# Pool queue: order and throttling of the row scatters of the next phase against the y gathers of the current phase

A Trainium2 kernel in raw Bass, reviewed for correctness before it was run.

## The reference

~~~python
import numpy as np
import jax
import jax.numpy as jnp
def _softmax(x, axis=-1):
    return jax.nn.softmax(x, axis=axis)
def _gelu(x):
    return jax.nn.gelu(x, approximate=True)
def _silu(x):
    return jax.nn.silu(x)
def _sigmoid(x):
    return jax.nn.sigmoid(x)
def _layernorm(x, axis=-1, eps=1e-05):
    m = jnp.mean(x, axis=axis, keepdims=True)
    v = jnp.var(x, axis=axis, keepdims=True)
    return (x - m) / jnp.sqrt(v + eps)
def _scatter_add(tgt, idx, src, axis=0):
    return tgt.at[idx].add(src)
def _segment_sum(src, seg, n):
    return jax.ops.segment_sum(src, seg, n)
kernel_name = 'mk_conv_preact_d2_conv_nchw1024_r4_456f6f'
def setup_inputs(seed: int=0):
    np.random.seed(seed)
    _w = jnp.asarray
    def _rec_inputs():
        import jax
        import jax.numpy as jnp
        _gk = jax.random.key(seed)
        x = -7.109e-05 + 0.9999 * jax.random.normal(jax.random.fold_in(_gk, 1), (16, 256, 32, 32), jnp.float32)
        return x
    x = _rec_inputs()
    def _L0_conv_setup():
        import jax, jax.numpy as jnp
        import numpy as np
        key = jax.random.key(seed)
        ks = jax.random.split(key, 7)
        B, C, H, W = (16, 256, 32, 32)
        E, R = (8, 16)
        return {'x': jax.random.normal(ks[0], (B, C, H, W), dtype=jnp.float32), 'W1': jax.random.normal(ks[1], (E, R, C), dtype=jnp.float32) * 0.03, 'b1': jax.random.normal(ks[2], (E, R), dtype=jnp.float32) * 0.01, 'W2': jax.random.normal(ks[3], (E, C, R), dtype=jnp.float32) * 0.03, 'b2': jax.random.normal(ks[4], (E, C), dtype=jnp.float32) * 0.01, 'Wg': jax.random.normal(ks[5], (E, C), dtype=jnp.float32) * 0.03, 'bg': jax.random.normal(ks[6], (E,), dtype=jnp.float32) * 0.01}
    _L0_conv_all = _L0_conv_setup()
    _L0_conv_in = {k: v for k, v in _L0_conv_all.items() if k in ('W1', 'b1', 'W2', 'b2', 'Wg', 'bg')}
    del _L0_conv_all
    def _L1_conv_setup():
        import jax, jax.numpy as jnp
        import numpy as np
        from jax import lax
        C1 = 256
        C2 = 256
        D_STATE = 8
        HEADS = 2
        D_INNER = 256
        D_HEAD = D_INNER // HEADS
        def _mobius_perm(mobius, H, W):
            ys, xs = jnp.meshgrid(jnp.linspace(-1.0, 1.0, H), jnp.linspace(-1.0, 1.0, W), indexing='ij')
            z = (xs + 1j * ys).reshape(-1).astype(jnp.complex64)
            perms = []
            for h in range(mobius.shape[0]):
                a, b, c, d = (mobius[h, 0], mobius[h, 1], mobius[h, 2], mobius[h, 3])
                s = jnp.sqrt(jnp.clip(jnp.abs(a * d - b * c), 0.001))
                a, b, c, d = (a / s, b / s, c / s, d / s)
                w = (a * z + b) / (c * z + d + 1e-06)
                score = jnp.real(w) + 1.3 * jnp.imag(w)
                perms.append(jnp.argsort(score))
            return jnp.stack(perms, 0)
        def _gather_last(v, idx):
            return jnp.take_along_axis(v, jnp.broadcast_to(idx, v.shape[:-1] + (idx.shape[-1],)), axis=-1)
        def _selective_scan(x, dt, A, Bt, Ct, D):
            Bsz, Hh, Dh, N = x.shape
            S = A.shape[-1]
            dA = jnp.exp(dt[:, :, None, :] * A[None, :, :, None])
            dB = dt[:, :, None, :] * Bt
            def step(h, inp):
                dA_t, dB_t, x_t, C_t = inp
                h = dA_t[:, :, None, :] * h + dB_t[:, :, None, :] * x_t[..., None]
                y_t = jnp.einsum('bhds,bhs->bhd', h, C_t)
                return (h, y_t)
            h0 = jnp.zeros((Bsz, Hh, Dh, S), x.dtype)
            inputs = (jnp.moveaxis(dA, -1, 0), jnp.moveaxis(dB, -1, 0), jnp.moveaxis(x, -1, 0), jnp.moveaxis(Ct, -1, 0))
            _, ys = lax.scan(step, h0, inputs)
            return jnp.moveaxis(ys, 0, -1) + D[None, :, None, None] * x
        key = jax.random.key(seed)
        ks = jax.random.split(key, 8)
        S = D_STATE
        x = jax.random.normal(ks[0], (8, C1, 32, 32), jnp.float32)
        in_proj_w = jax.random.normal(ks[1], (3 * D_INNER, C1), jnp.float32) / np.sqrt(C1)
        in_proj_b = jnp.zeros((3 * D_INNER,), jnp.float32)
        dw_w = jax.random.normal(ks[2], (D_INNER, 1, 3), jnp.float32) / np.sqrt(3.0)
        dw_b = jnp.zeros((D_INNER,), jnp.float32)
        dbc_w = jax.random.normal(ks[3], (HEADS * (1 + 2 * S), D_INNER), jnp.float32) / np.sqrt(D_INNER)
        dbc_b = jnp.zeros((HEADS * (1 + 2 * S),), jnp.float32)
        A_log = jnp.log(jnp.tile(jnp.arange(1, S + 1, dtype=jnp.float32), (HEADS, 1)))
        Dparam = jnp.ones((HEADS,), jnp.float32)
        mobius = jnp.tile(jnp.array([[1.0, 0.0, 0.0, 1.0]], jnp.float32), (HEADS, 1)) + 0.05 * jax.random.normal(ks[4], (HEADS, 4), jnp.float32)
        out_proj_w = jax.random.normal(ks[5], (C2, D_INNER), jnp.float32) / np.sqrt(D_INNER)
        out_proj_b = jnp.zeros((C2,), jnp.float32)
        return dict(x=x, in_proj_w=in_proj_w, in_proj_b=in_proj_b, dw_w=dw_w, dw_b=dw_b, dbc_w=dbc_w, dbc_b=dbc_b, A_log=A_log, Dparam=Dparam, mobius=mobius, out_proj_w=out_proj_w, out_proj_b=out_proj_b)
    _L1_conv_all = _L1_conv_setup()
    _L1_conv_in = {k: v for k, v in _L1_conv_all.items() if k in ('in_proj_w', 'in_proj_b', 'dw_w', 'dw_b', 'dbc_w', 'dbc_b', 'A_log', 'Dparam', 'mobius', 'out_proj_w', 'out_proj_b')}
    del _L1_conv_all
    return {'x': x, 'L0_conv_W1': _L0_conv_in['W1'], 'L0_conv_b1': _L0_conv_in['b1'], 'L0_conv_W2': _L0_conv_in['W2'], 'L0_conv_b2': _L0_conv_in['b2'], 'L0_conv_Wg': _L0_conv_in['Wg'], 'L0_conv_bg': _L0_conv_in['bg'], 'L1_conv_in_proj_w': _L1_conv_in['in_proj_w'], 'L1_conv_in_proj_b': _L1_conv_in['in_proj_b'], 'L1_conv_dw_w': _L1_conv_in['dw_w'], 'L1_conv_dw_b': _L1_conv_in['dw_b'], 'L1_conv_dbc_w': _L1_conv_in['dbc_w'], 'L1_conv_dbc_b': _L1_conv_in['dbc_b'], 'L1_conv_A_log': _L1_conv_in['A_log'], 'L1_conv_Dparam': _L1_conv_in['Dparam'], 'L1_conv_mobius': _L1_conv_in['mobius'], 'L1_conv_out_proj_w': _L1_conv_in['out_proj_w'], 'L1_conv_out_proj_b': _L1_conv_in['out_proj_b']}
def reference(x, L0_conv_W1, L0_conv_b1, L0_conv_W2, L0_conv_b2, L0_conv_Wg, L0_conv_bg, L1_conv_in_proj_w, L1_conv_in_proj_b, L1_conv_dw_w, L1_conv_dw_b, L1_conv_dbc_w, L1_conv_dbc_b, L1_conv_A_log, L1_conv_Dparam, L1_conv_mobius, L1_conv_out_proj_w, L1_conv_out_proj_b):
    import jax
    import jax.numpy as jnp
    def _L0_conv_ref(x, W1, b1, W2, b2, Wg, bg):
        import jax, jax.numpy as jnp
        import numpy as np
        y = jnp.mean(x, axis=(2, 3))
        gate = jax.nn.softmax(y @ Wg.T + bg, axis=1)
        h = jax.nn.relu(jnp.einsum('bc,erc->ber', y, W1) + b1)
        s = jnp.einsum('ber,ecr->bec', h, W2) + b2
        scale = jax.nn.sigmoid(jnp.einsum('bec,be->bc', s, gate))
        return x * scale[:, :, None, None]
    def _L1_conv_ref(x, in_proj_w, in_proj_b, dw_w, dw_b, dbc_w, dbc_b, A_log, Dparam, mobius, out_proj_w, out_proj_b):
        import jax, jax.numpy as jnp
        import numpy as np
        from jax import lax
        C1 = 256
        C2 = 256
        D_STATE = 8
        HEADS = 2
        D_INNER = 256
        D_HEAD = D_INNER // HEADS
        def _mobius_perm(mobius, H, W):
            ys, xs = jnp.meshgrid(jnp.linspace(-1.0, 1.0, H), jnp.linspace(-1.0, 1.0, W), indexing='ij')
            z = (xs + 1j * ys).reshape(-1).astype(jnp.complex64)
            perms = []
            for h in range(mobius.shape[0]):
                a, b, c, d = (mobius[h, 0], mobius[h, 1], mobius[h, 2], mobius[h, 3])
                s = jnp.sqrt(jnp.clip(jnp.abs(a * d - b * c), 0.001))
                a, b, c, d = (a / s, b / s, c / s, d / s)
                w = (a * z + b) / (c * z + d + 1e-06)
                score = jnp.real(w) + 1.3 * jnp.imag(w)
                perms.append(jnp.argsort(score))
            return jnp.stack(perms, 0)
        def _gather_last(v, idx):
            return jnp.take_along_axis(v, jnp.broadcast_to(idx, v.shape[:-1] + (idx.shape[-1],)), axis=-1)
        def _selective_scan(x, dt, A, Bt, Ct, D):
            Bsz, Hh, Dh, N = x.shape
            S = A.shape[-1]
            dA = jnp.exp(dt[:, :, None, :] * A[None, :, :, None])
            dB = dt[:, :, None, :] * Bt
            def step(h, inp):
                dA_t, dB_t, x_t, C_t = inp
                h = dA_t[:, :, None, :] * h + dB_t[:, :, None, :] * x_t[..., None]
                y_t = jnp.einsum('bhds,bhs->bhd', h, C_t)
                return (h, y_t)
            h0 = jnp.zeros((Bsz, Hh, Dh, S), x.dtype)
            inputs = (jnp.moveaxis(dA, -1, 0), jnp.moveaxis(dB, -1, 0), jnp.moveaxis(x, -1, 0), jnp.moveaxis(Ct, -1, 0))
            _, ys = lax.scan(step, h0, inputs)
            return jnp.moveaxis(ys, 0, -1) + D[None, :, None, None] * x
        Bsz, _, H, W = x.shape
        N = H * W
        heads, S = A_log.shape
        d_inner = dw_w.shape[0]
        d_head = d_inner // heads
        xz = jax.nn.silu(jnp.einsum('oc,bchw->bohw', in_proj_w, x) + in_proj_b[None, :, None, None])
        x_ssm, res, gate = jnp.split(xz, 3, axis=1)
        xf = x_ssm.reshape(Bsz, d_inner, N)
        xf = lax.conv_general_dilated(xf, dw_w, (1,), [(1, 1)], dimension_numbers=('NCH', 'OIH', 'NCH'), feature_group_count=d_inner) + dw_b[None, :, None]
        xf = jax.nn.silu(xf)
        x_h = xf.reshape(Bsz, heads, d_head, N)
        perm = _mobius_perm(mobius, H, W)
        x_h = _gather_last(x_h, perm[None, :, None, :])
        dbc = (jnp.einsum('oc,bcn->bon', dbc_w, xf) + dbc_b[None, :, None]).reshape(Bsz, heads, 1 + 2 * S, N)
        dt = jax.nn.softplus(dbc[:, :, 0])
        B_t = dbc[:, :, 1:1 + S]
        C_t = dbc[:, :, 1 + S:]
        dt = _gather_last(dt, perm[None, :, :])
        B_t = _gather_last(B_t, perm[None, :, None, :])
        C_t = _gather_last(C_t, perm[None, :, None, :])
        A = -jnp.exp(A_log)
        y_h = _selective_scan(x_h, dt, A, B_t, C_t, Dparam)
        inv = jnp.argsort(perm, axis=-1)
        y_h = _gather_last(y_h, inv[None, :, None, :])
        y = y_h.reshape(Bsz, d_inner, H, W)
        y = y * jax.nn.silu(gate) + res
        return jax.nn.silu(jnp.einsum('oc,bchw->bohw', out_proj_w, y) + out_proj_b[None, :, None, None])
    def _gn(v, G=32, eps=1e-05):
        B_, C_, H_, W_ = v.shape
        g = v.reshape(B_, G, C_ // G, H_, W_)
        m = jnp.mean(g, axis=(2, 3, 4), keepdims=True)
        s = jnp.var(g, axis=(2, 3, 4), keepdims=True)
        return ((g - m) / jnp.sqrt(s + eps)).reshape(v.shape)
    def _ln_c(v, eps=1e-06):
        m = jnp.mean(v, axis=1, keepdims=True)
        s = jnp.var(v, axis=1, keepdims=True)
        return (v - m) / jnp.sqrt(s + eps)
    def _ln_t(v, eps=1e-05):
        m = jnp.mean(v, axis=-1, keepdims=True)
        s = jnp.var(v, axis=-1, keepdims=True)
        return (v - m) / jnp.sqrt(s + eps)
    def _to_tokens(v):
        B_, C_, H_, W_ = v.shape
        return v.reshape(B_, C_, H_ * W_).transpose(0, 2, 1)
    def _from_tokens(t, like):
        B_, C_, H_, W_ = like.shape
        return t.transpose(0, 2, 1).reshape(B_, C_, H_, W_)
    x = x + _L0_conv_ref(_gn(x), L0_conv_W1, L0_conv_b1, L0_conv_W2, L0_conv_b2, L0_conv_Wg, L0_conv_bg)
    x = x + _L1_conv_ref(_gn(x), L1_conv_in_proj_w, L1_conv_in_proj_b, L1_conv_dw_w, L1_conv_dw_b, L1_conv_dbc_w, L1_conv_dbc_b, L1_conv_A_log, L1_conv_Dparam, L1_conv_mobius, L1_conv_out_proj_w, L1_conv_out_proj_b)
    return x
_drawn_inputs = setup_inputs
def setup_inputs(seed=0):
    import zlib
    import numpy as np
    out = dict(_drawn_inputs(seed))
    spreads = {'L1_conv_in_proj_b': (0.0, 0.311),
     'L1_conv_dw_b': (0.0, 0.8),
     'L1_conv_dbc_b': (0.0, 0.8),
     'L1_conv_Dparam': (1.0, 0.6),
     'L1_conv_out_proj_b': (0.0, 0.1)}
    factors = {'L0_conv_W1': 64.0,
     'L0_conv_b1': 64.0,
     'L0_conv_W2': 64.0,
     'L0_conv_b2': 64.0,
     'L0_conv_Wg': 64.0,
     'L0_conv_bg': 64.0,
     'L1_conv_A_log': 8.0,
     'L1_conv_mobius': 8.0}
    for name, (base, spread) in spreads.items():
        noise = np.random.default_rng([zlib.crc32(name.encode()), seed]).standard_normal(out[name].shape)
        drawn = base * np.exp(spread * noise) if base else spread * noise
        out[name] = jnp.asarray(drawn.astype(out[name].dtype))
    for name, factor in factors.items():
        out[name] = (out[name] * factor).astype(out[name].dtype)
    return out
~~~

## The kernel before

This version passed the check below.

Parts that the change does not touch are left out, as marked.

~~~python
import numpy as np
from contextlib import ExitStack
import concourse.bass as bass
from concourse import mybir
F32 = mybir.dt.float32
U32 = mybir.dt.uint32
ALU = mybir.AluOpType
ACT = mybir.ActivationFunctionType
AX = mybir.AxisListType
P = 128
B, C, IMG = 16, 256, 32
N = IMG * IMG
CT = C // P
H, S = 2, 8
E, R = 8, 16
NB = 2
PH = B // NB
NT = N // P
L = 16
CPT = P // L
NC = N // L
K1 = 1 + 2 * S
ROW = NB * (P + K1)
XROW = NB * (P + S + 1)
CROW = NB * (1 + S)
Q = NB * NT
HALF = 512
EPS = 1e-5
SEG, CUM = 0, Q * L
EEW = CUM + Q
ARG, BETWEEN, CTURN = EEW, EEW + 2 * Q, EEW + 3 * Q
D_CHUNK, D_UPTO, D_BLOCK, D_W = 0, NT, 2 * NT, 3 * NT
CONST_WIDTHS = dict(ident=P, after=P, upto=P, ones=P, fromstart=L, chunk=CPT, causal=P // 2, diag=L, gridcol=2 * NT,
                    block=P, behind=P, earlier=CPT, again=H * Q, own=NT, carry=P,
                    before=P, group=P)
SETUP_ONLY = ("before", "group")
CONST_AT = {}
# ... lines 38 to 41 left out
SETUP_W = sum(CONST_WIDTHS[_name] for _name in SETUP_ONLY)
CONST_W = _at - SETUP_W
PRM_P, PRM_S, PRM_B, PRM_BIAS, PRM_W = 0, 2, 4, 6, 12
GROUPS = ((0, 2 * NB), (2 * NB, B - 2 * NB))
# ... lines 46 to 65 left out
def build(nc, x_d, w1g_d, b1g_d, w2_d, b2_d, inw_d, inb_d, dww_d, dwb_d, dbcw_d, dbcb_d, alog_d,
          alogt_d, dpar_d, mob_d, outw_d, outb_d, const_d, out_d):
    with ExitStack() as ctx:
        def sb(name, width, dt=F32):
            return ctx.enter_context(nc.sbuf_tensor(name, [P, width], dt))
        def sem(name):
            return ctx.enter_context(nc.semaphore(name))
# ... lines 73 to 76 left out
        xt_d = nc.dram_tensor("xt_scratch", [H * N, ROW], F32)
        yt_d = nc.dram_tensor("yt_scratch", [H * N, NB * P], F32)
        cd_d = nc.dram_tensor("cd_scratch", [H * N, S * NB], F32)
        HK = H * K1
        XB = 3
# ... lines 82 to 112 left out
        W_OFF = S * EEW
        HQ = H * Q
        DO, DN, UPTO = (k * HQ for k in (10, 11, 12))
        U = CT * B
        W1G, B1G, W2, B2 = 0, 272, 408, 664
        BN, A_SUM, A_SQ, MEAN, SQ, T, SQR = 2048, 2432, 2448, 2464, 2496, 2528, 2560
        VAR, MG, TMP, SC, RSTD, A_, B_, HID = 2688, 2720, 2752, 2784, 2816, 2848, 2880, 2912
        GROUP_AT = 3200
        STAGED = (xb[0], xb[1], xb[2], gt, big, xp, gt, big)
        BY_ACT = 4
        TIES, LATER, BASE, RANK = 16, 32, 48, 64
        ROW_TILES = 4
        INB, DWW, DWB, OUTB, DBCB, ANEG, DPAR, MOB, ANEGT = 0, 6, 12, 14, 16, 50, 66, 68, 84
        pj = [ctx.enter_context(nc.psum_tensor(f"pj{i}", [P, HALF], F32)) for i in range(4)]
        tp = [ctx.enter_context(nc.psum_tensor(f"tp{i}", [P, HALF], F32)) for i in range(2)]
        sg = ctx.enter_context(nc.psum_tensor("sg", [P, HALF], F32))
        st = ctx.enter_context(nc.psum_tensor("st", [P, HALF], F32))
# ... lines 130 to 138 left out
        out_stored = [[sem(f"out_stored{par}{b}") for b in range(NB)] for par in range(XB)]
        rows_scattered = sem("rows_scattered")
        x_rows_in = [sem(f"x_rows_in{h}") for h in range(H)]
        dbc_rows_in = sem("dbc_rows_in")
# ... lines 143 to 145 left out
        y_gathered = [sem(f"y_gathered{h}") for h in range(H)]
        staged_in = [[sem(f"staged_in{i}{b}") for b in range(NB)] for i in range(XB, PH)]
        proj_in = sem("proj_in")
        scores_ready = sem("scores_ready")
# ... lines 150 to 157 left out
        pool_set = sem("pool_set")
        mob_v = sem("mob_v")
        chain_v = sem("chain_v")
        chain_p = sem("chain_p")
        chain_a = sem("chain_a")
        stats_done = sem("stats_done")
        stats_done_a = sem("stats_done_a")
        setup_v = sem("setup_v")
        setup_a = sem("setup_a")
        params_ready = sem("params_ready")
        ranks_ready = sem("ranks_ready")
        pcur_ready = sem("pcur_ready")
        x_scaled = sem("x_scaled")
        a_full, a_drained = sem("a_full"), sem("a_drained")
        g_full, g_drained = sem("g_full"), sem("g_drained")
        e_full, e_drained = sem("e_full"), sem("e_drained")
        o_full, o_drained = sem("o_full"), sem("o_drained")
        r_drained = sem("r_drained")
        x_full, x_drained = sem("x_full"), sem("x_drained")
        r_full = sem("r_full")
        c_full = sem("c_full")
        y_full, y_drained = sem("y_full"), sem("y_drained")
        stage_ready = sem("stage_ready")
        conv_step = [sem(f"conv_step{ct}") for ct in range(CT)]
        xf_ready = sem("xf_ready")
        sp_v = sem("sp_v")
        sp_a = sem("sp_a")
        r_ready = sem("r_ready")
        sg_full = sem("sg_full")
        ee_ready = sem("ee_ready")
        w_ready = sem("w_ready")
        bc_step = sem("bc_step")
        bblk_ready = sem("bblk_ready")
        cblk_ready = sem("cblk_ready")
        m_step = sem("m_step")
        mblk_ready = sem("mblk_ready")
        st_full = sem("st_full")
        scan_step = sem("scan_step")
        carry_ready = sem("carry_ready")
        carry_full = sem("carry_full")
        states_ready = sem("states_ready")
        g_ready = sem("g_ready")
        z_ready = sem("z_ready")
        out_ready = sem("out_ready")
        pool_passed = sem("pool_passed")
        A_U, R_U, G_U, E_U, O_U = NB * 4, H * NB * 2, NB * 4, NB * 4, NB * 4
        X_U, Y_U = NB * NT, NB * H * 2
        BIAS_TILES = NT // 2
        BIAS_U = 1 + NT // BIAS_TILES
        def wait(eng, semaphore, value):
            if isinstance(value, int) and value <= 0:
                return
            eng.wait_ge(semaphore, value)
        def first(i):
            return isinstance(i, int) and i == 0
        def last_phase(i):
            return isinstance(i, int) and i == PH - 1
        def ends_next(i):
            return isinstance(i, int) and i >= PH - 2
        def residual_at(i):
            return stage if last_phase(i) else rs
        def x_loads(i):
            return 16 * (1 + i // XB)
        def x_landed(i, b):
            return x_in[i][b] if i < XB else staged_in[i - XB][b]
        def staged(i, b, ct, off=0, n=N):
            return v(STAGED[i], (b * CT + ct) * N + off, (1, n))
        def comparison(h, j, off, n):
            if j < ROW_TILES:
                tensor, at = ((crow, 2 * N), (mblk, 0))[h]
                at += sum(N - k * P for k in range(j)) // 2
                off -= j * P
            else:
                tensor, at = (bblk, cblk)[h], (j - ROW_TILES) * (N - ROW_TILES * P) // 2
                off -= ROW_TILES * P
            return v(tensor, at + off // 2, (1, n // 2)).bitcast(mybir.dt.bfloat16)
        def x_view(par, b, ct, off=0, n=N):
            return v(xb[par], (b * CT + ct) * N + off, (1, n))
        x_dram = x_d.rearrange("b (t p) n -> p b t n", p=P)
        out_dram = out_d.rearrange("b (t p) n -> p b t n", p=P)
        block = ctx.enter_context(nc.Block())
        @block.sync
        def _(sp):
            def load_x(i, par, b):
                at = i * NB + b
                sp.dma_start(v(xb[par], b * CT * N, (CT * N, 1), (N, CT), (1, N)), x_dram[:, at:at + 1]).then_inc(x_in[par][b], 16)
            def load_for_statistics(i):
                for b in range(NB):
                    if i < XB:
                        load_x(i, i, b)
                    else:
                        at = i * NB + b
                        sp.dma_start(v(STAGED[i], b * CT * N, (N, CT), (1, N)), x_dram[:, at]).then_inc(staged_in[i - XB][b], 16)
            sp.dma_start(v(small, MOB, (1, 8)), bass.AP(mob_d.tensor, 0, [[0, P], [1, 8]])).then_inc(grid_in, 16)
            sp.dma_start(cst[:, :], const_d[:, P:CONST_W]).then_inc(grid_in, 16)
            sp.dma_start(v(dw, HK, (1, P)), const_d[:, 0:P]).then_inc(grid_in, 16)
            load_for_statistics(0)
            load_for_statistics(1)
            sp.dma_start(v(inw, 0, (3 * C, CT), (1, 3 * C)), inw_d).then_inc(proj_in, 16)
            for ct in range(CT):
                sp.dma_start(v(dw, (1 - ct) * (HK + P), (1, HK)), dbcw_d[:, ct]).then_inc(proj_in, 16)
            load_for_statistics(2)
            load_for_statistics(3)
            sp.dma_start(v(outw, 0, (C, CT), (1, C)), outw_d).then_inc(proj_in, 16)
            load_for_statistics(4)
            load_for_statistics(5)
            for i in (6, 7):
                sp.wait_ge(stats_done, i - 2)
                sp.wait_ge(stats_done_a, min(i - 2, BY_ACT) * NB)
                load_for_statistics(i)
            def store_c(i):
                sp.wait_ge(rows_scattered, 256 * (i + 1))
                sp.dma_start(bass.AP(cd_d, 0, [[S * NB, P], [P * S * NB, H * NT], [1, S * NB]]),
                             bass.AP(xt_d, NB * (P + 1 + S), [[ROW, P], [P * ROW, H * NT], [1, S * NB]])).then_inc(c_stored, 16)
            def load_rows(i):
                if first(i):
                    sp.wait_ge(stats_done, 6)
                else:
                    sp.wait_ge(r_full, 2 * H * i)
                sp.dma_start(v(cn, 0, (CROW, H * NT), (1, CROW)),
                             bass.AP(xt_d, NB * (P + S), [[ROW, P], [P * ROW, H * NT], [1, CROW]])).then_inc(dbc_rows_in, 16)
                def by_places(h, off, width):
                    return (v(xp, h * NT * XROW + off, (XROW, NT), (1, width)),
                            bass.AP(xt_d, h * N * ROW + off, [[NT * ROW, P], [ROW, NT], [1, width]]))
                for h in range(H):
                    sp.dma_start(*by_places(h, NB * P, NB * (S + 1))).then_inc(dbc_rows_in, 16)
                for h in range(H):
                    sp.dma_start(*by_places(h, 0, NB * P)).then_inc(x_rows_in[h], 16)
            def load_c(i):
                sp.wait_ge(c_stored, 16 * (i + 1))
                if not first(i):
                    sp.wait_ge(y_full, i * Y_U)
                run = NT * L * S * NB
                for h in range(H):
                    sp.dma_start(v(crow, h * run, (1, run)), bass.AP(cd_d, h * CPT * run, [[run, CPT], [0, L], [1, run]])).then_inc(crow_in[h], 16)
            def store_y(i, h):
                sp.wait_ge(r_drained, i * R_U + (h + 1) * 4)
                for b, p0, parts, to in ((0, 0, P, 0), (1, 0, P // 2, P // 2), (1, P // 2, P // 2, 0)):
                    sp.dma_start(bass.AP(yt_d, (h * N + to * NT) * NB * P + b * P, [[NT * NB * P, parts], [NB * P, NT], [1, P]]),
                                 v(rs, h * NT * NB * P + b * P, (NB * P, NT), (1, P), parts=parts, p0=p0)).then_inc(y_stored[h], 16)
            def store_out(i, b):
                sp.wait_ge(out_ready, (i * NB + b + 1) * CT)
                at = i * NB + b
                sp.dma_start(out_dram[:, at:at + 1], v(xb[i % XB], b * CT * N, (CT * N, 1), (N, CT), (1, N))).then_inc(out_stored[i % XB][b], 16)
            def cycle(i):
                if 0 < i < PH - 2:
                    for b in range(NB):
                        sp.wait_ge(out_stored[(i - 1) % XB][b], 16 * ((i - 1) // XB + 1))
                        load_x(i + 2, (i + 2) % XB, b)
                for h in range(H):
                    store_y(i, h)
                if i < PH - 1:
                    store_c(i + 1)
                    load_rows(i + 1)
                    load_c(i + 1)
                for b in range(NB):
                    store_out(i, b)
            store_c(0)
            load_rows(0)
            load_c(0)
            for i in range(PH):
                cycle(i)
            for i in range(PH - XB, PH):
                for b in range(NB):
                    sp.wait_ge(out_stored[i % XB][b], 16 * (i // XB + 1))
        @block.gpsimd
        def _(pool):
            def hold(semaphore, value):
                if isinstance(value, int) and value <= 0:
                    return
                pool.wait_ge(semaphore, value)
                pool.sem_inc(pool_passed, 1)
            def scale_x(i, images=range(NB)):
                if i < NB:
                    hold(scales_ready, 1)
                else:
                    hold(pcur_ready, i + 1)
                par = i % XB
                for b in images:
                    hold(x_in[par][b], x_loads(i))
                    params = v(pcur, (par * NB + b) * PRM_W, (1, PRM_W))
                    for ct in range(CT):
                        last = nc.gpsimd.tensor_scalar(x_view(par, b, ct), x_view(par, b, ct),
                                                       params[:, PRM_P + ct:PRM_P + ct + 1],
                                                       params[:, PRM_B + ct:PRM_B + ct + 1], ALU.mult, ALU.add)
                    last.then_inc(x_scaled, 1)
            def scatter(i):
                for nt in range(NT):
                    if nt % BIAS_TILES == 0:
                        hold(stage_ready, i * BIAS_U + 2 + nt // BIAS_TILES)
                    if nt == 0:
                        hold(dbc_rows_in, 16 * (1 + H) * i)
                        for h in range(H):
                            hold(x_rows_in[h], 16 * i)
                        hold(c_stored, 16 * i)
                    for h in range(H):
                        k = h * NT + nt
                        pool.indirect_dma_start(
                            out=xt_d.ap(), out_offset=bass.IndirectOffsetOnAxis(ap=idx[:, k:k + 1], axis=0),
                            in_=v(stage, (nt * H + h) * ROW, (1, ROW)), in_offset=None).then_inc(rows_scattered, 16)
            def scattered(i):
                hold(rows_scattered, 256 * (i + 1))
            def gather(i, h):
                hold(y_stored[h], 48 * (i + 1))
                if h == 0:
                    hold(w_ready, H * (i + 1))
                for nt in range(NT):
                    k = h * NT + nt
                    pool.indirect_dma_start(
                        out=v(crow, k * NB * P, (1, NB * P)), out_offset=None, in_=yt_d.ap()[0:(h + 1) * N],
                        in_offset=bass.IndirectOffsetOnAxis(ap=idx[:, k:k + 1], axis=0)).then_inc(y_gathered[h], 16)
                if h == H - 1:
                    hold(y_gathered[0], 128 * (i + 1))
                    hold(y_gathered[1], 128 * (i + 1))
            def cycle(i):
                if 0 < i < PH - 2:
                    scale_x(i + 2, (0,))
                if i < PH - 1:
                    scatter(i + 1)
                if i < PH - 2:
                    scale_x(i + 2, (1,) if i else range(NB))
                if i < PH - 1:
                    scattered(i + 1)
                for h in range(H):
                    gather(i, h)
            def spread(h):
                nc.gpsimd.tensor_tensor(v(mblk, h * N, (P, NT), (1, P)), v(bc8, 7 * H * NT + h * NT, (1, NT), (0, P)),
                                        const("ident", (0, NT), (1, P)), ALU.mult).then_inc(diag_ready, 1)
            def compare(h, j):
                mine = v(m16, h * NT + j, (1, 1))
                lo, hi = ROW_TILES * P, j * P + P
                def row(a, b):
                    return v(crow, h * N + a, (1, b - a))
                last = nc.gpsimd.tensor_scalar(comparison(h, j, lo, hi - lo), row(lo, hi), mine, None, ALU.is_gt)
                if j < NT - 1:
                    nc.gpsimd.tensor_scalar(comparison(h, j, hi, N - hi), row(hi, N), mine, None, ALU.is_ge)
                else:
                    last.then_inc(compared, 1)
            nc.gpsimd.memset(onesb[:, :], 1.0)
            for h in range(H):
                for j in range(NT):
                    nc.gpsimd.memset(v(m16, BASE + h * NT + j, (1, 1)), float(h * N + (N - j * P if j < ROW_TILES else 0)))
            nc.gpsimd.memset(v(m16, LATER, (1, H * NT)), 0.0)
            nc.gpsimd.memset(v(rs, BN, (1, CT * B * 12)), 0.0).then_inc(pool_set, 1)
            hold(grid_in, 3 * 16)
            hold(scores_ready, 1)
            for h in range(H):
                spread(h)
            scale_x(0, (1,))
            hold(score_rows_out, 1)
            for h in range(H):
                for j in range(ROW_TILES, NT):
                    compare(h, j)
                scale_x(1, (h,))
            hold(ranks_ready, 1)
            scatter(0)
            scattered(0)
            for i in range(PH):
                cycle(i)
        @block.scalar
        def _(act):
            def bcast(src, n):
                return bass.AP(src.tensor, 0, [[0, P], [1, n]])
            act.dma_start(v(rseg, 0, (1, P)), const_d[:, CONST_W:CONST_W + P]).then_inc(weights_in, 16)
            act.dma_start(v(rs, GROUP_AT, (1, P)), const_d[:, CONST_W + P:CONST_W + 2 * P]).then_inc(weights_in, 16)
            act.dma_start(v(rs, W1G, (136, CT), (1, 136)), w1g_d).then_inc(weights_in, 16)
            act.dma_start(v(rs, B1G, (1, 136), parts=1), b1g_d).then_inc(weights_in, 16)
            act.dma_start(v(rs, W2, (1, C)), w2_d).then_inc(weights_in, 16)
            act.dma_start(v(rs, B2, (1, C), parts=E), b2_d).then_inc(weights_in, 16)
            act.dma_start(v(small, ANEG, (1, 16)), bcast(alog_d, 16)).then_inc(weights_in, 16)
            act.dma_start(v(small, ANEGT, (1, H)), alogt_d).then_inc(weights_in, 16)
            act.dma_start(v(small, INB, (1, 6)), inb_d).then_inc(weights_in, 16)
            act.wait_ge(mob_v, 1)
            nc.scalar.activation(v(small, MOB + 10, (1, 2)), v(small, MOB + 8, (1, 2)), ACT.Sqrt).then_inc(setup_a, 1)
            nc.scalar.preload_act_table_set("natural_log_exp_and_others")
            def statistics(i, b):
                image = i * NB + b
                spare = v(xf[b], 0, (1, N)), v(xf[b], N, (1, N))
                wait(act, stats_done_a, image - 1)
                act.wait_ge(x_landed(i, b), 16)
                src = staged(i, b, 1)
                nc.scalar.activation(spare[0], src, ACT.Identity, accum_out=v(rs, A_SUM + image, (1, 1)))
                nc.scalar.activation(spare[1], src, ACT.Square, accum_out=v(rs, A_SQ + image, (1, 1))).then_inc(stats_done_a, 1)
            def deviation(g, given):
                lo, n = GROUPS[g]
                variance = v(rs, VAR + lo, (B, CT), (1, n))
                nc.scalar.preload_act_table_set("sqrt_and_others")
                act.wait_ge(chain_v, g * V_CHAIN + given)
                nc.scalar.activation(variance, variance, ACT.Sqrt).then_inc(chain_a, 1)
            def softmax(g):
                n = GROUPS[g][1]
                act.wait_ge(chain_v, g * V_CHAIN + V_MAX)
                nc.scalar.activation(v(rs, HID, (1, E), parts=n), v(rs, HID, (1, E), parts=n), ACT.Exp,
                                     bias=v(rs, HID + 140, (1, 1), parts=n), accum_out=v(rs, HID + 141, (1, 1), parts=n)).then_inc(chain_a, 1)
            def sigmoid(g):
                lo, n = GROUPS[g]
                act.wait_ge(chain_p, g * P_CHAIN + P_EXPERT)
                nc.scalar.activation(v(rs, SC + lo, (B, CT), (1, n)), v(pj[3] if g else st, 0, (n, CT), (1, n)), ACT.Exp,
                                     scale=-1.0).then_inc(chain_a, 1)
            for i in range(2):
                for b in range(NB):
                    statistics(i, b)
            act.wait_ge(weights_in, 9 * 16)
            nc.scalar.activation(v(small, ANEG, (1, 16)), v(small, ANEG, (1, 16)), ACT.Exp).then_inc(setup_a, 1)
            nc.scalar.activation(v(small, ANEGT, (1, H)), v(small, ANEGT, (1, H)), ACT.Exp).then_inc(setup_a, 1)
            act.dma_start(v(small, DPAR, (1, 2)), bcast(dpar_d, 2)).then_inc(proj_in, 16)
            act.dma_start(v(small, DBCB, (1, H * K1)), bcast(dbcb_d, H * K1)).then_inc(proj_in, 16)
            act.dma_start(v(small, DWW, (1, 6)), dww_d).then_inc(proj_in, 16)
            act.dma_start(v(small, DWB, (1, 2)), dwb_d).then_inc(proj_in, 16)
            act.dma_start(v(small, OUTB, (1, 2)), outb_d).then_inc(proj_in, 16)
            act.wait_ge(score_rows, 1)
            for k in range(4):
                nc.scalar.copy(v(crow, k * HALF, (1, HALF)), pj[k][:, :])
            nc.scalar.copy(v(m16, 0, (1, H * NT)), v(sg, 0, (1, H * NT))).then_inc(score_rows_out, 1)
            deviation(0, V_VAR)
            nc.scalar.preload_act_table_set("natural_log_exp_and_others")
            softmax(0)
            statistics(2, 0)
            sigmoid(0)
            statistics(2, 1)
            deviation(0, V_VAR2)
            act.wait_ge(scales_ready, 1)
            nc.scalar.activation(x_view(0, 0, 1), x_view(0, 0, 1), ACT.Identity, bias=v(pcur, PRM_B + 1, (1, 1)),
                                 scale=v(pcur, PRM_P + 1, (1, 1))).then_inc(x_first, 1)
            statistics(3, 0)
            nc.scalar.preload_act_table_set("silu_and_others")
            act.wait_ge(proj_in, 9 * 16)
            def bias(par, b, ot):
                return v(pcur, (par * NB + b) * PRM_W + PRM_BIAS + ot, (1, 1))
            def project(i, par, b, ot):
                act.wait_ge(pcur_ready, i + 1)
                if b or not first(i):
                    act.wait_ge(conv_step[ot], (i * NB + b) * 3)
                for nt in range(2):
                    k = b * 4 + ot * 2 + nt
                    act.wait_ge(a_full, i * A_U + k + 1)
                    nc.scalar.activation(v(xs, ot * (N + 2) + 1 + nt * HALF, (1, HALF)), pj[k % 4][:, :], ACT.Silu,
                                         bias=bias(par, b, ot)).then_inc(a_drained, 1)
            def first_tap(i, b, ot):
                act.wait_ge(a_drained, i * A_U + b * 4 + ot * 2 + 2)
                wait(act, x_full, (i - 1) * X_U + (b + 1) * NT)
                nc.scalar.activation(v(xf[b], ot * N, (1, N)), v(xs, ot * (N + 2), (1, N)), ACT.Copy,
                                     scale=v(small, DWW + ot * 3, (1, 1))).then_inc(conv_step[ot], 1)
            def convolved(i, b):
                for ot in range(CT):
                    act.wait_ge(conv_step[ot], (i * NB + b + 1) * 3)
                    nc.scalar.activation(v(xf[b], ot * N, (1, N)), v(xf[b], ot * N, (1, N)), ACT.Silu,
                                         bias=v(small, DWB + ot, (1, 1))).then_inc(xf_ready, 1)
            def softplus(i):
                if not first(i):
                    nc.scalar.preload_act_table_set("natural_log_exp_and_others")
                act.wait_ge(sp_v, i * 10 + 1)
                nc.scalar.activation(v(dts, 64, (1, 64)), v(dts, 0, (1, 64)), ACT.Exp, scale=-1.0).then_inc(sp_a, 1)
                act.wait_ge(sp_v, i * 10 + 2)
                nc.scalar.activation(v(dts, 192, (1, 64)), v(dts, 128, (1, 64)), ACT.Ln).then_inc(sp_a, 1)
            def decays(i, h):
                act.wait_ge(sg_full, i * H + h + 1)
                wait(act, w_ready, i * H + h)
                wait(act, states_ready, (i * H + h - 1) * NT)
                if first(i) and h == 0:
                    act.wait_ge(stats_done, PH)
                for b in range(NB):
                    half = dict(parts=P // NB, p0=b * (P // NB))
                    nc.scalar.activation(v(dcy, h * D_W, (1, D_W), **half), v(sg, ARG + b * NT, (Q, 3), (1, NT), **half), ACT.Exp,
                                         scale=v(small, ANEGT + h, (1, 1), **half))
                for s in range(S):
                    last = nc.scalar.activation(v(big, s * EEW, (1, EEW)), v(sg, 0, (1, EEW)), ACT.Exp,
                                                scale=v(small, ANEG + h * S + s, (1, 1)))
                last.then_inc(ee_ready, 1)
            def rows_out(i, b, tiles=range(NT)):
                if b == 0 and tiles[0] == 0:
                    wait(act, rows_scattered, 256 * i)
                for nt in tiles:
                    act.wait_ge(x_full, i * X_U + b * NT + nt + 1)
                    o = nt * H * ROW
                    nc.scalar.copy(v(stage, o + b * P, (ROW, H), (1, P)), v(tp[nt % 2], 0, (P + HK, H), (1, P)))
                    nc.scalar.copy(v(stage, o + NB * P + b, (ROW, H), (NB, K1)),
                                   v(tp[nt % 2], P, (K1, H), (1, K1))).then_inc(x_drained, 1)
            def result(i, h, half):
                if h == 0 and half == 0:
                    wait(act, out_ready, i * NB * CT)
                if first(i) and h == 1 and half == 0:
                    act.wait_ge(params_ready, 1)
                act.wait_ge(r_full, (i * H + h) * 2 + half + 1)
                for b in range(NB):
                    nc.scalar.copy(v(rs, (h * NT + half * 4) * NB * P + b * P, (NB * P, 4), (1, P)),
                                   v(pj[2 * half + b], 0, (P, 4), (1, P))).then_inc(r_drained, 1)
            def gate(i, par, units):
                for k in units:
                    b, ct, nt = k // 4, k // 2 % 2, k % 2
                    if k == 0:
                        wait(act, o_full, i * O_U)
                        if first(i):
                            act.wait_ge(stats_done, 7)
                            act.wait_ge(pcur_ready, 2)
                    act.wait_ge(g_full, i * G_U + k + 1)
                    nc.scalar.activation(v(gt, (b * CT + ct) * N + nt * HALF, (1, HALF)), pj[k % 4][:, :], ACT.Silu,
                                         bias=bias(par, b, 4 + ct)).then_inc(g_drained, 1)
            def gate_again(i, b, ct):
                act.wait_ge(g_drained, i * G_U + b * 4 + ct * 2 + 2)
                g = v(gt, (b * CT + ct) * N, (1, N))
                nc.scalar.activation(g, g, ACT.Silu).then_inc(g_ready, 1)
            def residual(i, par, units=range(E_U)):
                if not last_phase(i):
                    for h in range(H):
                        act.wait_ge(y_stored[h], 48 * (i + 1))
                elif units[0] == 0:
                    act.wait_ge(rows_scattered, 256 * PH)
                for k in units:
                    ct, b, nt = k // 4, k // 2 % 2, k % 2
                    act.wait_ge(e_full, i * E_U + k + 1)
                    nc.scalar.activation(v(residual_at(i), (b * CT + ct) * N + nt * HALF, (1, HALF)), pj[k % 4][:, :], ACT.Silu,
                                         bias=bias(par, b, 2 + ct)).then_inc(e_drained, 1)
            def output(i, units):
                for k in units:
                    b, ot, nt = k // 4, k // 2 % 2, k % 2
                    if k % 4 == 0:
                        act.wait_ge(z_ready, i * 4 + 3 + b)
                    act.wait_ge(o_full, i * O_U + k + 1)
                    nc.scalar.activation(v(rs, (b * CT + ot) * N + nt * HALF, (1, HALF)), pj[k % 4][:, :], ACT.Silu,
                                         bias=v(small, OUTB + ot, (1, 1))).then_inc(o_drained, 1)
            def cycle(i):
                par = i % XB
                more, beyond = i < PH - 1, i < PH - 2
                if more:
                    rows_out(i + 1, 1)
# ... lines 584 to 645 left out
            convolved(1, 1)
            for i in range(PH):
                cycle(i)
        @block.vector
        def _(dve):
# ... lines 651 to 840 left out
            AXO, UO, WO, LO, MO = (k * 2 * HQ for k in range(5))
            DB, DBE, CS = 0, Q * S, 2 * Q * S
# ... lines 843 to 942 left out
            def token_weights(i, h):
# ... lines 944 to 947 left out
                W = v(big, W_OFF, (Q * L, S), (L, Q), (1, L))
# ... lines 949 to 985 left out
            def cycle(i):
                more, beyond = i < PH - 1, i < PH - 2
                if beyond and not first(i):
                    take_params(i + 2)
# ... lines 990 to 1093 left out
            factors(0, 0)
            for i in range(PH):
                cycle(i)
        @block.tensor
        def _(pe):
# ... lines 1099 to 1276 left out
            def cycle(i):
                par = i % XB
                more, beyond = i < PH - 1, i < PH - 2
                chunk_sums(i, 0, 0)
                segments(i, 1)
# ... lines 1282 to 1366 left out
            turn_c(0, 0)
            for i in range(PH):
                cycle(i)
def kernel(**inputs):
# ... lines 1371 to 1383 left out
    arrays = dict(
# ... lines 1385 to 1396 left out
        alogt=np.ascontiguousarray(np.tile(w[L1 + "A_log"].reshape(H, S).T, (NB * CPT, 1))),
# ... lines 1398 to 1404 left out
    for name, a in arrays.items():
        a = np.ascontiguousarray(a)
        feeds[f"in_{name}"] = a
        args.append(nc.dram_tensor(f"in_{name}", a.shape, mybir.dt.from_np(a.dtype), kind="ExternalInput").ap())
    out = nc.dram_tensor("out_0", (B, C, N), F32, kind="ExternalOutput").ap()
# ... lines 1410 to 1413 left out
~~~

## The change

The Pool engine issues sixteen indirect scatters for phase `i + 1` and sixteen indirect gathers for phase `i`. Until now it waited for every scatter before issuing the first gather. The change lets the head-0 gathers go out once half of the scatter increments have arrived, then waits for the rest before the head-1 gathers. About the same number of Pool DMAs stay outstanding, while the first y rows arrive earlier.

~~~diff
--- before.py
+++ after.py
@@ -354,10 +354,10 @@
                         k = h * NT + nt
                         pool.indirect_dma_start(
                             out=xt_d.ap(), out_offset=bass.IndirectOffsetOnAxis(ap=idx[:, k:k + 1], axis=0),
                             in_=v(stage, (nt * H + h) * ROW, (1, ROW)), in_offset=None).then_inc(rows_scattered, 16)
-            def scattered(i):
-                hold(rows_scattered, 256 * (i + 1))
+            def scattered(i, open=0):
+                hold(rows_scattered, 256 * (i + 1) - open)
             def gather(i, h):
                 hold(y_stored[h], 48 * (i + 1))
                 if h == 0:
                     hold(w_ready, H * (i + 1))
@@ -376,11 +376,13 @@
                     scatter(i + 1)
                 if i < PH - 2:
                     scale_x(i + 2, (1,) if i else range(NB))
                 if i < PH - 1:
+                    scattered(i + 1, 128)
+                gather(i, 0)
+                if i < PH - 1:
                     scattered(i + 1)
-                for h in range(H):
-                    gather(i, h)
+                gather(i, 1)
             def spread(h):
                 nc.gpsimd.tensor_tensor(v(mblk, h * N, (P, NT), (1, P)), v(bc8, 7 * H * NT + h * NT, (1, NT), (0, P)),
                                         const("ident", (0, NT), (1, P)), ALU.mult).then_inc(diag_ready, 1)
             def compare(h, j):
~~~

## The check

The check is the build for the chip, then a run in the instruction-level simulator with its race detector on. The run must end, and the outputs must be finite and agree with the reference within bounds. The ways it can end:

A. it passes
B. a data race: two accesses to the same memory (SBUF, PSUM or DRAM) that nothing orders, a PSUM bank conflict among them
C. a semaphore race: a wait that different increments can meet, or an increment or clear that is not ordered with a wait and can change what the wait sees
D. deadlock or hang: instructions wait on each other for ever, whether the build finds the cycle, the simulator stops, or the run times out
E. NaN or inf turns up in an output or on the way
F. wrong values: finite, but they differ from the reference by more than the check allows
G. a read of memory that was never written or still holds another tile's data, or an access out of bounds
H. the build refuses the kernel: no space, an operand or instruction that the hardware rules do not allow, or a check of the builder such as low-precision accumulation
I. the chip stops the program with an error

## The review, before the run

**Counts.** `scatter(i)` issues NT·H = 16 DMAs, each with `.then_inc(rows_scattered, 16)`, which is 256 per phase. In `cycle(i)`, `scattered(i + 1, 128)` waits for 256·(i+2) − 128. That is 384, 640, … 1920 for i = 0…6, against full totals of 512, 768, … 2048. Every threshold can be reached, and none is skipped by `value <= 0`. The last trip has no scatter and takes neither wait.

**What the new wait can be met by.** This place deserves the least trust. At the wait for 384 in trip 0, 256 are settled by the earlier `scattered(0)`. The next sixteen DMAs can all be in flight on the same semaphore, and the wait asks for 128 of their 256. Any eight completions meet it, as do partial engine completions of more than eight.

The hold on `stage_ready` at nt = 4 orders the issue of the second eight scatters after staging work. It does not order them after completion of the first eight. The Trainium skill's DMA page says that completion is not FIFO. It also says that two DMAs in flight sharing one semaphore make an intermediate count meaningless as to which of them landed.

The old code has no such wait among the lines shown. `y_gathered` is waited at 128, `y_stored` at 48 and `rows_scattered` at multiples of 256. `x_in`, `staged_in`, `out_stored`, `crow_in` and `x_rows_in` are split by image or head so that no partial count is needed. No data seems to depend on which eight scatters finished, but a detector that judges the wait itself still sees an ambiguous one.

**Later waits on `rows_scattered`.** `store_c`, `rows_out` and the last `residual` wait for full multiples of 256. The full `scattered(i + 1)` still precedes `gather(i, 1)` and `scatter(i + 2)`, so those waits stay unambiguous.

**Data of the overlapped DMAs.** The open scatters read `stage` and `idx` and write `xt_d`. The head-0 gathers read `yt_d` and `idx` and write `crow` columns 0…2047. Nothing is shared for writing.

**Reuse of `stage`.** `rows_out` waits for `rows_scattered` directly before its copies. The last phase, which puts the residual in `stage`, waits for 256·PH. Neither relies on `y_gathered[0]` implying that the scatter has finished.

**Reuse of `crow`.** `hold(w_ready, H * (i + 1))` still precedes the head-0 gather, and `load_c(i + 1)` still waits for `y_full` over both heads. The old scatter wait guarded neither. The DVE reads behind `w_ready` are not shown.

**`xt_d`.** `store_c(i + 1)` waits for 256·(i + 2) before the SP reads of the new rows. `scatter(i + 2)` still holds on `dbc_rows_in`, `x_rows_in` and `c_stored`.

**Deadlock.** `gather(i, 0)` needs `y_stored[0]` and `w_ready` of phase i, as before. The SP stores both heads of y before it blocks in `store_c(i + 1)`. Scatters already issued complete without further help from Pool. No cycle appears.

**Queue depth.** At most about eight scatters plus eight gathers are outstanding, no more than the sixteen of one scatter phase before.

**`pool_passed`.** Each `hold` increments it, so it now gains one more per trip for seven trips. No visible line waits for it. A count-based waiter in the omitted vector or tensor code would be disturbed, which is a small remaining risk.

**Numerics and bounds.** Indices, shapes, dtypes and arithmetic are unchanged. `yt_d.ap()[0:(h + 1) * N]` keeps its bound.

Chances: A 0.24, B 0.05, C 0.65, D 0.02, E 0.005, F 0.015, G 0.01, H 0.005, I 0.005.

Forecast: C

## The result

The version failed with a semaphore race.

~~~text
SemaphoreRace: Pool (I-618) waits for semaphore $114 rows_scattered >= 640, which can be met by Pool (I-563) (incremented it to 528), Pool (I-566) (incremented it to 544), Pool (I-569) (incremented it to 560), Pool (I-572) (incremented it to 576), Pool (I-575) (incremented it to 592), Pool (I-578) (incremented it to 608), Pool (I-581) (incremented it to 624), Pool (I-584) (incremented it to 640) and also by Pool (I-589) (incremented it to 656), Pool (I-592) (incremented it to 672), Pool (I-595) (incremented it to 688), Pool (I-598) (incremented it to 704), Pool (I-601) (incremented it to 720), Pool (I-604) (incremented it to 736), Pool (I-607) (incremented it to 752), Pool (I-610) (incremented it to 768): on hardware the wait may pass after either.
~~~

## The repair

A later version passed the same check. Against the failing version:

~~~diff
--- before.py
+++ after.py
@@ -349,20 +349,20 @@
                         hold(dbc_rows_in, 16 * (1 + H) * i)
                         for h in range(H):
                             hold(x_rows_in[h], 16 * i)
                         hold(c_stored, 16 * i)
                     for h in range(H):
                         k = h * NT + nt
                         pool.indirect_dma_start(
                             out=xt_d.ap(), out_offset=bass.IndirectOffsetOnAxis(ap=idx[:, k:k + 1], axis=0),
                             in_=v(stage, (nt * H + h) * ROW, (1, ROW)), in_offset=None).then_inc(rows_scattered, 16)
-            def scattered(i, open=0):
-                hold(rows_scattered, 256 * (i + 1) - open)
+            def scattered(i):
+                hold(rows_scattered, 256 * (i + 1))
             def gather(i, h):
                 hold(y_stored[h], 48 * (i + 1))
                 if h == 0:
                     hold(w_ready, H * (i + 1))
                 for nt in range(NT):
                     k = h * NT + nt
                     pool.indirect_dma_start(
                         out=v(crow, k * NB * P, (1, NB * P)), out_offset=None, in_=yt_d.ap()[0:(h + 1) * N],
                         in_offset=bass.IndirectOffsetOnAxis(ap=idx[:, k:k + 1], axis=0)).then_inc(y_gathered[h], 16)
@@ -370,20 +370,18 @@
                     hold(y_gathered[0], 128 * (i + 1))
                     hold(y_gathered[1], 128 * (i + 1))
             def cycle(i):
                 if 0 < i < PH - 2:
                     scale_x(i + 2, (0,))
                 if i < PH - 1:
                     scatter(i + 1)
                 if i < PH - 2:
                     scale_x(i + 2, (1,) if i else range(NB))
-                if i < PH - 1:
-                    scattered(i + 1, 128)
                 gather(i, 0)
                 if i < PH - 1:
                     scattered(i + 1)
                 gather(i, 1)
             def spread(h):
                 nc.gpsimd.tensor_tensor(v(mblk, h * N, (P, NT), (1, P)), v(bc8, 7 * H * NT + h * NT, (1, NT), (0, P)),
                                         const("ident", (0, NT), (1, P)), ALU.mult).then_inc(diag_ready, 1)
             def compare(h, j):
                 mine = v(m16, h * NT + j, (1, 1))
~~~

## Which parts matter

Each of these was run through the same check:

- only the part of the repair at lines 379 to 380 (from `if i < PH - 1:`) of the failing version: passed the check

## Why

**Where the count comes from.** `scatter(i)` issues sixteen indirect DMAs on one semaphore, each with `.then_inc(rows_scattered, 16)`, so a phase adds 256. The changed `cycle(i)` then calls `scattered(i + 1, 128)`, which becomes `hold(rows_scattered, 256 * (i + 1) - open)`. That threshold lies in the middle of one phase's increments.

**The reported wait.** 640 = 256·3 − 128, so this is `scattered(2, 128)`, called in trip i = 1. The full `scattered(1)` of trip 0 had already waited for 512. The first increment in the message, 528, is therefore the first scatter of phase 2, and 768 is its sixteenth and last.

The message splits the sixteen in two. Eight increments bring the count to 528 through 640, and eight more bring it to 656 through 768. The split falls at nt = 4, where `hold(stage_ready, i * BIAS_U + 2 + nt // BIAS_TILES)` stands between I-584 and I-589.

**Why it is a race.** That hold delays the issue of the second eight scatters until staging work is done. It does not wait for the first eight to complete. When the Pool engine reaches I-618, all sixteen have been issued and any of them may still be in flight.

The count 640 can be made up of the first eight, or partly of increments from the second eight. The values printed beside the instructions are those of the simulated order, which the message does not take as fixed on hardware. A wait for 768 needs every increment of the phase, so it can be met in only one way.

**The repair.** It deletes the call `scattered(i + 1, 128)` together with its `if i < PH - 1:`. The run of that part alone, lines 379 to 380, passed, so these two lines are the fault and their removal is enough. Restoring the old signature of `scattered` only tidies: with `open=0` the function already waits for `256 * (i + 1)`.

The repair keeps the overlap. `gather(i, 0)` still goes out before the full `scattered(i + 1)`, and `gather(i, 1)` after it. That order is not part of the fault.

**Cure or silence.** The ambiguous wait is gone, so the race is removed and not hidden. In the printed code nothing needed the half count. The head-0 gathers read `yt_d` and `idx` and write `crow`; the open scatters read `stage` and `idx` and write `xt_d`. The readers of the scattered rows, such as `store_c`, wait for full multiples of 256.

What is lost is the intended throttle: up to sixteen scatters and eight head-0 gathers may be outstanding together. If a real throttle were wanted, one semaphore per head or per half of the tiles, each waited at its full count, would give an unambiguous one, and the present waiters on `rows_scattered` would then have to be adapted (not run).

**Not settled.** The same form of wait, for 384, comes earlier, in trip 0, and the message does not name it. Whether something in the omitted engine code orders those scatters, or the detector reports by another rule, is not shown. The effect of the deeper Pool queue on time or on a chip was not run.

## On a chip

The wait could pass on a chip with up to all sixteen scatters still open: the Trainium skill's DMA page says that DMAs in flight on one semaphore can fill each other's count. In the printed code no data hangs on which scatters finished, and the full wait follows before `gather(i, 1)`, so the likely harm is only a looser throttle than intended. This rests on that page and the printed code; no run on a chip is shown.

## The review in hindsight

The forecast was right. The deciding step was to ask what could meet the new threshold: "The next sixteen DMAs can all be in flight on the same semaphore, and the wait asks for 128 of their 256." Noting that the `stage_ready` hold at nt = 4 orders issue and not completion closed one way in which the first eight might have been settled. The contrast with the full-count waits elsewhere supported it.

There is one real flaw. Under queue depth the review wrote "At most about eight scatters plus eight gathers are outstanding", although it had said earlier that "partial engine completions of more than eight" can meet the wait. Since each DMA's 16 is made of separate engine increments, eight from each of the sixteen scatters also make 128, and then all sixteen are still open. The half count therefore did not bound the number of open DMAs.

The review worked its example on 384 in trip 0, while the tool reported 640 in trip 1. The form of the wait is the same, but the printed evidence does not show that the first of these waits was flagged.

## What to carry to other kernels

When a change lowers a wait on a DMA semaphore below the total of what has been issued, list every DMA that may then be in flight on that semaphore. If more of them can add to the count than the wait needs, and no wait for completion orders the extra ones behind those counted, the wait is ambiguous, and the checker may refuse it even where no data depends on it. Order of issue on one queue does not help, and a partial count need not bound how many DMAs are still open. Wait for the full count, use a separate semaphore for each group and wait for that group's full count, or drop the wait once it is checked that nothing needs it.
